# Attention edge loop regrouped from batches to pairs: query expansion, clip and exponential, and the step order of PE, ACT and DVE

A Trainium2 kernel in raw Bass, reviewed for correctness before it was run.

## The reference

~~~python
import numpy as np
import jax
import jax.numpy as jnp
def _softmax(x, axis=-1):
    return jax.nn.softmax(x, axis=axis)
def _gelu(x):
    return jax.nn.gelu(x, approximate=True)
def _silu(x):
    return jax.nn.silu(x)
def _sigmoid(x):
    return jax.nn.sigmoid(x)
def _layernorm(x, axis=-1, eps=1e-05):
    m = jnp.mean(x, axis=axis, keepdims=True)
    v = jnp.var(x, axis=axis, keepdims=True)
    return (x - m) / jnp.sqrt(v + eps)
def _scatter_add(tgt, idx, src, axis=0):
    return tgt.at[idx].add(src)
def _segment_sum(src, seg, n):
    return jax.ops.segment_sum(src, seg, n)
kernel_name = 'mk_gnn_resnorm_d1_gnn_r8_697fc6'
def setup_inputs(seed: int=0):
    np.random.seed(seed)
    _w = jnp.asarray
    def _rec_inputs():
        import jax
        import jax.numpy as jnp
        _gk = jax.random.key(seed)
        x = -0.0003713 + 1 * jax.random.normal(jax.random.fold_in(_gk, 1), (6250, 256), jnp.float32)
        src = jax.random.randint(jax.random.fold_in(_gk, 2), (100000,), 0, 6250, jnp.int32)
        dst = jax.random.randint(jax.random.fold_in(_gk, 3), (100000,), 0, 6250, jnp.int32)
        _o = jnp.argsort(dst, stable=True)
        src = src[_o]
        dst = dst[_o]
        return (x, src, dst)
    x, src, dst = _rec_inputs()
    def _L0_gnn_setup():
        import jax, jax.numpy as jnp
        import numpy as np
        import math
        N_NODES = 6250
        N_EDGES = 200000
        C = 256
        H = 8
        HD = C // H
        def _layernorm(x, g, b, eps=1e-05):
            mu = jnp.mean(x, axis=-1, keepdims=True)
            var = jnp.mean(jnp.square(x - mu), axis=-1, keepdims=True)
            return (x - mu) * jax.lax.rsqrt(var + eps) * g + b
        key = jax.random.key(seed)
        ks = jax.random.split(key, 16)
        s = 0.02
        d = {'feat': jax.random.normal(ks[0], (N_NODES, C), jnp.float32), 'edge_src': jax.random.randint(ks[1], (N_EDGES,), 0, N_NODES), 'edge_dst': jax.random.randint(ks[2], (N_EDGES,), 0, N_NODES), 'Wq': jax.random.normal(ks[3], (C, C), jnp.float32) * s, 'bq': jnp.zeros((C,), jnp.float32), 'Wk': jax.random.normal(ks[4], (C, C), jnp.float32) * s, 'bk': jnp.zeros((C,), jnp.float32), 'Wv': jax.random.normal(ks[5], (C, C), jnp.float32) * s, 'bv': jnp.zeros((C,), jnp.float32), 'Wp': jax.random.normal(ks[6], (C, C), jnp.float32) * s, 'bp': jnp.zeros((C,), jnp.float32), 'ln_g': jnp.ones((C,), jnp.float32), 'ln_b': jnp.zeros((C,), jnp.float32), 'W1': jax.random.normal(ks[7], (4 * C, C), jnp.float32) * s, 'b1': jnp.zeros((4 * C,), jnp.float32), 'W2': jax.random.normal(ks[8], (C, 4 * C), jnp.float32) * s, 'b2': jnp.zeros((C,), jnp.float32)}
        return d
    _L0_gnn_all = _L0_gnn_setup()
    _L0_gnn_in = {k: v for k, v in _L0_gnn_all.items() if k in ('Wq', 'bq', 'Wk', 'bk', 'Wv', 'bv', 'Wp', 'bp', 'ln_g', 'ln_b', 'W1', 'b1', 'W2', 'b2')}
    del _L0_gnn_all
    return {'x': x, 'src': src, 'dst': dst, 'L0_gnn_Wq': _L0_gnn_in['Wq'], 'L0_gnn_bq': _L0_gnn_in['bq'], 'L0_gnn_Wk': _L0_gnn_in['Wk'], 'L0_gnn_bk': _L0_gnn_in['bk'], 'L0_gnn_Wv': _L0_gnn_in['Wv'], 'L0_gnn_bv': _L0_gnn_in['bv'], 'L0_gnn_Wp': _L0_gnn_in['Wp'], 'L0_gnn_bp': _L0_gnn_in['bp'], 'L0_gnn_ln_g': _L0_gnn_in['ln_g'], 'L0_gnn_ln_b': _L0_gnn_in['ln_b'], 'L0_gnn_W1': _L0_gnn_in['W1'], 'L0_gnn_b1': _L0_gnn_in['b1'], 'L0_gnn_W2': _L0_gnn_in['W2'], 'L0_gnn_b2': _L0_gnn_in['b2']}
def reference(x, src, dst, L0_gnn_Wq, L0_gnn_bq, L0_gnn_Wk, L0_gnn_bk, L0_gnn_Wv, L0_gnn_bv, L0_gnn_Wp, L0_gnn_bp, L0_gnn_ln_g, L0_gnn_ln_b, L0_gnn_W1, L0_gnn_b1, L0_gnn_W2, L0_gnn_b2):
    import jax
    import jax.numpy as jnp
    def _L0_gnn_ref(feat, edge_src, edge_dst, Wq, bq, Wk, bk, Wv, bv, Wp, bp, ln_g, ln_b, W1, b1, W2, b2):
        import jax, jax.numpy as jnp
        import numpy as np
        import math
        N_NODES = 6250
        N_EDGES = 200000
        C = 256
        H = 8
        HD = C // H
        def _layernorm(x, g, b, eps=1e-05):
            mu = jnp.mean(x, axis=-1, keepdims=True)
            var = jnp.mean(jnp.square(x - mu), axis=-1, keepdims=True)
            return (x - mu) * jax.lax.rsqrt(var + eps) * g + b
        n = feat.shape[0]
        q = (feat @ Wq.T + bq).reshape(n, H, HD)
        k = (feat @ Wk.T + bk).reshape(n, H, HD)
        v = (feat @ Wv.T + bv).reshape(n, H, HD)
        score = jnp.einsum('ehd,ehd->eh', q[edge_dst], k[edge_src])
        score = jnp.clip(score / math.sqrt(HD), -10.0, 10.0)
        smax = jax.ops.segment_max(score, edge_dst, num_segments=n)
        smax = jnp.where(jnp.isfinite(smax), smax, 0.0)
        ex = jnp.exp(score - smax[edge_dst])
        den = jax.ops.segment_sum(ex, edge_dst, num_segments=n)
        alpha = ex / den[edge_dst]
        wv = jax.ops.segment_sum(alpha[:, :, None] * v[edge_src], edge_dst, num_segments=n).reshape(n, C)
        y = wv @ Wp.T + bp
        x = feat + y
        h = _layernorm(x, ln_g, ln_b)
        h = jax.nn.gelu(h @ W1.T + b1, approximate=False) @ W2.T + b2
        return x + h
    x = _layernorm(x + _L0_gnn_ref(x, src, dst, L0_gnn_Wq, L0_gnn_bq, L0_gnn_Wk, L0_gnn_bk, L0_gnn_Wv, L0_gnn_bv, L0_gnn_Wp, L0_gnn_bp, L0_gnn_ln_g, L0_gnn_ln_b, L0_gnn_W1, L0_gnn_b1, L0_gnn_W2, L0_gnn_b2), axis=-1)
    return x
_drawn_inputs = setup_inputs
def setup_inputs(seed=0):
    import zlib
    import numpy as np
    out = dict(_drawn_inputs(seed))
    spreads = {'L0_gnn_bq': (0.0, 0.8),
     'L0_gnn_bk': (0.0, 0.8),
     'L0_gnn_bv': (0.0, 0.504),
     'L0_gnn_bp': (0.0, 0.1),
     'L0_gnn_ln_g': (1.0, 0.6),
     'L0_gnn_ln_b': (0.0, 0.8),
     'L0_gnn_b1': (0.0, 0.485),
     'L0_gnn_b2': (0.0, 0.1)}
    factors = {'L0_gnn_Wq': 8.0, 'L0_gnn_Wk': 8.0, 'L0_gnn_Wv': 4.196, 'L0_gnn_Wp': 2.694}
    for name, (base, spread) in spreads.items():
        noise = np.random.default_rng([zlib.crc32(name.encode()), seed]).standard_normal(out[name].shape)
        drawn = base * np.exp(spread * noise) if base else spread * noise
        out[name] = jnp.asarray(drawn.astype(out[name].dtype))
    for name, factor in factors.items():
        out[name] = (out[name] * factor).astype(out[name].dtype)
    return out
~~~

## The kernel before

This version passed the check below.

Parts that the change does not touch are left out, as marked.

~~~python
import concourse.bass as bass
from concourse import mybir
from contextlib import ExitStack
P = 128
C, H = 256, 8
HD = C // H
HIDDEN = 4 * C
KC = C // P
FC = HIDDEN // P
ACC = C + H
KVW = 2 * C + H
TILES = 4
SLOTS = 8
HALF_TURN = SLOTS // 2
HALF = 16
WIN = 32
PAUSE = 64
WINDOW_STARTS = (0, 10, 25, 41)
PAIR_TILES = 2 * TILES
STORE_ROWS = 80
FIRST_OUT = WIN
CLIP = 10.0
SCALE = float(HD) ** -0.5
EPS = 1e-5
ROOT_SHARE = float(C) ** -0.5
ROOT_STEPS = 3 + 3 + 5 + 1
NORM_STEPS = 2 + ROOT_STEPS
ROOT_MAGIC = float(0x5F3759DF)
NO_NODE = 1 << 20
SB = 2 * P
X_SLOTS = 9
ST_SLOTS = 4
EARLY_Q = 2
CHECK_FROM = 3
CHECK_STEPS = 13
BIAS_SPLIT = (14, 16, 18)
X_TILE = TILES - 1
X_FIRST = 3
X_ODD = 7
X_SLOT = 7
EX_COL = 0
IOTA_COL = 2 * TILES * H
GENERAL_STEPS = 15 + FC + 2 * NORM_STEPS
def configure(nodes, edges):
# ... lines 45 to 47 left out
    NODES, EDGES = nodes, edges
    HALVES = -(-edges // (P * HALF))
    BATCHES = HALVES * HALF // TILES
    PAIRS = BATCHES // 2
    TURNS = -(-(BATCHES + 3) // SLOTS)
    LOOPED = max(TURNS - 7, 0) // 2
    LOOP_FROM = 6 if LOOPED else TURNS - 1
    X_TURN = 2 if LOOPED else TURNS
    X_EARLY = X_FIRST + X_ODD
    X_TILES = [(0, 0, 3), (0, 1, 2), (0, 1, 3)]
    X_TILES += [divmod(2 * p + 5, SLOTS) + (X_TILE,) for p in range(X_ODD)]
    X_TILES += [(turn, X_SLOT, X_TILE) for turn in range(TURNS) if x_turn(turn)]
    EDGE_COLS = BATCHES * TILES
    FULL_TILES, REST = divmod(edges, P)
    UNITS = max(-(-(nodes + STORE_ROWS) // SB), EARLY_Q)
    Q_UNITS = EARLY_Q + TURNS - 1
    Q_CHECKED = (PAIRS - 2) // 4
    ROWS = UNITS * SB
    KV_HALVES = sum(kv_halves(u) for u in range(UNITS))
    SUPERBLOCKS = -(-nodes // SB)
    FIRST_ROWS = nodes - (SUPERBLOCKS - 1) * SB
    WINDOWS = -(-nodes // P)
    CHECKED = PAIRS // 4
    LAST_TILES = FULL_TILES - (PAIRS - 1) * PAIR_TILES
def kv_halves(u):
    return 1 if u * SB + P >= NODES else 2
def x_turn(turn):
    return not isinstance(turn, int) or X_TURN <= turn < LOOP_FROM + 2 * LOOPED
def x_early(turn, i):
# ... lines 77 to 92 left out
def gnn_program(nc, xT, x, x_src, w_qkvT, b_kv, wpT, b_rows, ln_gb, w1T, b1, w2T, edge_src, edge_dst, edge_dstT,
                bases, out):
    f32, f32r, i32 = mybir.dt.float32, mybir.dt.float32r, mybir.dt.int32
    ALU, ACT, AX = mybir.AluOpType, mybir.ActivationFunctionType, mybir.AxisListType
    kv_dram = nc.dram_tensor("kv_rows", [KV_HALVES * P, 2 * C], f32).ap()
    q_dram = nc.dram_tensor("q_rows", [Q_UNITS * SB, 2 * C], f32r).ap()
    q_rows_dram = q_dram.bitcast(f32)
    agg_dram = nc.dram_tensor("agg_rows", [ROWS, ACC], f32).ap()
    ctx, early = ExitStack(), ExitStack()
    with ctx:
        def sb(name, shape, dt=f32, stack=ctx):
            return stack.enter_context(nc.sbuf_tensor(name, shape, dt))
        def sem(name):
            return ctx.enter_context(nc.semaphore(name))
# ... lines 107 to 183 left out
        quad = ctx.enter_context(nc.psum_tensor("quad", [P, 4, 512], f32))
        bank4 = ctx.enter_context(nc.psum_tensor("bank4", [P, 512], f32))
        bank5 = ctx.enter_context(nc.psum_tensor("bank5", [P, 512], f32))
        bank6 = ctx.enter_context(nc.psum_tensor("bank6", [P, 512], f32))
        bank7 = ctx.enter_context(nc.psum_tensor("bank7", [P, 512], f32))
# ... lines 189 to 444 left out
        def inverse_roots(tiles, step):
# ... lines 446 to 458 left out
            step(nc.vector.scalar_tensor_tensor(shift, mv[:, tiles, 0:1], -1.0, y, ALU.mult, ALU.mult))
        def scale_rows(to, rows, first, tiles=range(2)):
            for a in tiles:
                last = nc.scalar.activation(to[:, a], rows[:, a], ACT.Identity, scale=root[:, first + a, 0:1],
                                            bias=root[:, first + a, 5:6])
            return last
        def norm_rows(to, rows, first):
            for a in range(2):
                last = nc.vector.tensor_scalar(to[:, a], rows[:, a], mv[:, first + a, 0:1],
# ... lines 468 to 484 left out
        def _(sp):
# ... lines 486 to 489 left out
            def load_unit(u):
                if u >= X_SLOTS:
                    sp.wait_ge(s_xlo, u - X_SLOTS + 1)
                    sp.wait_ge(s_xq, min(u - X_SLOTS + 1, EARLY_Q))
                sp.dma_start(xT_sb[:, u % X_SLOTS], xT[:, u * SB:(u + 1) * SB].rearrange("(k p) n -> p k n", p=P))\
                    .then_inc(s_x[u % X_SLOTS], 16)
            def load_destination_rows(turn, t):
                cols = bass.ds(turn * (SLOTS * P) + t * (HALF_TURN * P), HALF_TURN * P)
                sp.dma_start(dst_rows[:, t], edge_dstT[:, cols]).then_inc(s_drow[t], 16)
            load_weight(0)
            load_unit(0)
# ... lines 501 to 510 left out
            for u in range(UNITS):
# ... lines 512 to 515 left out
                if u + X_SLOTS < UNITS:
                    load_unit(u + X_SLOTS)
                if u == min(BIAS_SPLIT[2], UNITS - 1):
                    sp.wait_ge(s_bias, 2)
                    sp.dma_start(bias_rows[1:2].bitcast(f32), bias_lo[:].bitcast(f32)).then_inc(s_lo, 16)
# ... lines 521 to 526 left out
                sp.wait_ge(s_qb, EARLY_Q + e + 1)
                sp.dma_start(q_rows_dram[e * SB:(e + 1) * SB, :].rearrange("(a p) n -> p a n", p=P),
                             unit_parts(early_q[e]))\
                    .then_inc(s_qst, 16)
            def pair_base(p):
                sp.sem_inc(s_gate_sp, 1)
                return sp.value_load(bases_sb[0:1, bass.ds(p, 1)], min_val=0, max_val=NODES - 1)
            def load_q_windows(p, slot):
                if exists(p - 4, PAIRS):
                    sp.wait_ge(s_qe, 2 * p - 6)
                base = pair_base(p)
                for i in range(TILES):
                    sp.dma_start(row_parts(qwin[WIN * i:WIN * (i + 1), slot]),
                                 q_rows_dram[bass.ds(base + WINDOW_STARTS[i], WIN), :])\
                        .then_inc(s_qwin[slot], 16)
            def load_next_rows(turn, t):
                sp.wait_ge(s_ohT, 4 * turn + 2 * t + 2)
                sp.sem_inc(s_gate_sp, 1)
                load_destination_rows(turn + 1, t)
            def load_sources(turn, parity, t):
                for b in range(4):
                    sp.wait_ge(s_kv[4 * t + b], kv_done(turn, 4 * t + b))
                    sp.sem_inc(s_gate_sp, 1)
                buffer = 2 * parity + t
                sp.dma_start(src_sb[:, buffer], edge_src[:, bass.ds((2 * turn + (4 + t)) * HALF, HALF)])\
                    .then_inc(s_src[buffer], 16)
            def load_q_unit(turn):
                if exists(turn - 1, Q_UNITS - EARLY_Q):
# ... lines 555 to 650 left out
            for a in range(2):
                sp.wait_ge(f_out, SUPERBLOCKS + a)
                first = (last - 1) * SB + FIRST_ROWS + a * P
                sp.dma_start(out[first:first + P, :], y_out[:, a]).then_inc(f_st, 16)
            sp.wait_ge(f_st, 16 * (SUPERBLOCKS + 1))
            def general():
                sp.sem_inc(g_turn, 1)
                def window(w):
                    sp.wait_ge(g_turn, w * (HALVES * HALF) + 1)
                    sp.sem_inc(s_gate_sp, 1)
                    sp.dma_start(row_parts(qwin[:, 0]), q_rows_dram[bass.ds(w * P, P), :]).then_inc(g_q, 16)
                def group(n, g):
                    sp.wait_ge(g_turn, n * HALF + 1)
# ... lines 664 to 686 left out
        def _(pool):
# ... lines 688 to 711 left out
            for k in range(len(X_TILES)):
                pool.wait_ge(s_mm, min(4 + 14 * k // 9, KV_HALVES))
                nc.gpsimd.indirect_dma_start(
                    out=x_rows(k), out_offset=None, in_=x,
# ... lines 716 to 726 left out
            def edges(turn, r, parity):
                for i in range(SLOTS):
# ... lines 729 to 732 left out
                    if i % 4 == 0:
                        pool.wait_ge(s_src[buffer], 16 * (r + 1))
                    if exists(n - SLOTS, BATCHES):
                        pool.wait_ge(s_part, n - SLOTS + 1)
                        pool.sem_inc(s_gate_pool, 1)
                    if exists(n - 2, BATCHES):
# ... lines 739 to 741 left out
                    for t in range(tiles):
                        col = (i % 4) * TILES + t
                        gather_rows(kv[:, i, t, 0:2 * C], src_sb[:, buffer, col:col + 1]).then_inc(s_kv[i], 16)
                        pause(i % 2, t, t == tiles - 1)
            turns(pool, edges)
            def general():
                def group(n, g):
                    pool.wait_ge(g_src, 16 * (n + 1))
                def tile(m, n, i):
                    pool.wait_ge(g_turn, m + 1)
                    pool.sem_inc(s_gate_pool, 1)
                    gather_rows(kv[:, 0, 0, 0:2 * C], src_sb[:, 0, i:i + 1]).then_inc(g_kv[i], 16)
                general_tiles(pool, group_start=group, tile=tile)
            on_general(pool, general)
        @block.tensor
        def _(pe):
# ... lines 758 to 776 left out
            for u in range(UNITS):
                if u:
                    pe.wait_ge(s_xlo, u + 1)
                for a in range(kv_halves(u)):
# ... lines 781 to 783 left out
                    if n == 0:
                        first_rows(quad[:, 0, :]).then_inc(s_mm, 1)
                        continue
                    split_matmul(quad[:, n % 4, :], [(
# ... lines 788 to 790 left out
            def early_units():
# ... lines 792 to 795 left out
                for e in range(EARLY_Q):
                    n = KV_HALVES + e
                    pe.wait_ge(s_kvb, n - 3)
                    bias_twice(quad[:, n % 4], BQ)
                    for a in range(2):
                        rows = quad[:, n % 4, a * C:(a + 1) * C]
                        for k in range(KC):
                            last = nc.tensor.matmul(rows, early_x[e][:, k, a * P:(a + 1) * P], wqkv_in[:, k, 0:C],
                                                    start=False, stop=(a == 1 and k == KC - 1))
                    last.then_inc(s_qm, 1)
                for e in range(EARLY_Q):
                    pe.wait_ge(s_qb, e + 1)
                    subtract_rounded(quad[:, (KV_HALVES + e) % 4], early_q[e]).then_inc(s_qm, 1)
            def merge(p, slot):
                pe.wait_ge(s_stc, p + 1)
                pe.wait_ge(s_csel, p + 1)
                nc.tensor.matmul(bank4[:, 0:ACC], place[:, slot % 2], staged[:, slot % 2], start=True, stop=True)\
                    .then_inc(s_mrg, 1)
            def q_rows(n, slot, p, uses):
                pe.wait_ge(s_qwin[slot // 2], 64 * uses)
                pe.wait_ge(s_ohT, p + 1)
                if exists(n - 1, BATCHES):
                    pe.wait_ge(s_prod, n)
                cols = slice(slot % 2 * P, (slot % 2 + 1) * P)
                for part in range(2):
                    for i in range(TILES):
                        rows = slice(WIN * i, WIN * (i + 1))
                        last = nc.tensor.matmul(quad[:, i, 0:C], onehotT[rows, slot // 2, cols],
                                                qwin[rows, slot // 2, part], start=(part == 0), stop=(part == 1))
                last.then_inc(s_qe, 1)
            def sums(n, slot, p):
                pe.wait_ge(s_ev, n + 1)
                if slot % 2 == 0 and exists(p - 1, PAIRS):
                    pe.wait_ge(s_accc, p)
                for i in range(TILES):
                    last = nc.tensor.matmul(bank4[WIN * i:WIN * (i + 1), 0:ACC],
                                            onehot[:, slot // 2, TILES * (slot % 2) + i, :], kv[:, slot, i, C:KVW],
                                            start=(slot % 2 == 0 and (i > 0 or not exists(p - 1, PAIRS))),
                                            stop=(slot % 2 == 1), skip_group_check=(i == 0))
# ... lines 835 to 849 left out
            def project_x(k, columns, bank=bank7):
                pe.wait_ge(s_xgTc, k + 1)
                bias_matmul(bank[:], BKV)
                for j in range(KC):
                    last = nc.tensor.matmul(bank[:], columns[:, j], wqkv_in[:, j, C:3 * C], start=False,
                                            stop=(j == KC - 1))
                last.then_inc(s_xkvm, 1)
            def first_x_tiles():
                pe.wait_ge(s_xe, 16 * X_EARLY)
                transpose_x(0, x_rows(0), bank7, 0)
                transpose_x(1, x_rows(1), bank7, SB)
                transpose_x(2, x_rows(2), bank4, 0)
                project_x(0, hT[:, :, 0:P])
                pe.wait_ge(s_xgTc, X_FIRST)
                project_x(1, hT[:, :, P:SB], bank4)
                pe.wait_ge(s_qb, 2 * EARLY_Q)
                q_rows(0, 0, 0, 1)
                pe.wait_ge(s_xkv, 1)
                project_x(2, xgT)
            def transpose_wv(s):
                pe.wait_ge(f_wv, s + 1)
                if exists(s + 1, Q_UNITS - EARLY_Q):
                    pe.wait_ge(f_qb, 2 * s + 4)
                if exists(s - 2, SUPERBLOCKS):
                    pe.wait_ge(f_z, s - 1)
                wv_transposes().then_inc(f_wvT, 1)
            def project_out(s):
                pe.wait_ge(f_wvTc, s + 1)
                if isinstance(s, int) and s == 0:
                    pe.wait_ge(s_wp, 16)
                out_projection().then_inc(f_y, 1)
# ... lines 881 to 885 left out
            def ffn1(s, pair):
# ... lines 887 to 891 left out
                ffn1_pair(pair).then_inc(f_f1, 1)
            def ffn2(s, part):
                if part == 0 and isinstance(s, int) and s == 0:
                    pe.wait_ge(s_w2, 32)
                if part == 0:
                    pe.wait_ge(f_gelu, s + 1)
                    if exists(s + 1, SUPERBLOCKS):
                        pe.wait_ge(f_x2, s + 2)
                    else:
                        pe.wait_ge(f_z, s)
                last = ffn2_part(F2_PARTS[part])
                if part == 2:
                    last.then_inc(f_f2, 1)
            def edges(turn, r, parity):
                for i in range(SLOTS):
                    n = SLOTS * turn + i
                    if exists(n + 1, BATCHES):
                        q_rows(n + 1, (i + 1) % SLOTS, 4 * turn + (i + 1) // 2, turn + (i + 1) // SLOTS + 1)
                    if i % 2 == 0 and exists(4 * turn + i // 2 - 2, PAIRS):
                        merge(4 * turn + i // 2 - 2, (i // 2 + 2) % 4)
                    if i != 5:
                        node_steps(turn, i)
                    if exists(n - 2, BATCHES):
                        sums(n - 2, (i - 2) % SLOTS, 4 * turn + (i - 2) // 2)
                    if i == 5:
                        node_steps(turn, i)
            def last_ffn1(s, pair, bank):
                pe.wait_ge(f_hT, s + 1)
                ffn1_pair(pair, quad[:, bank]).then_inc(f_f1, 1)
            def node_steps(turn, i):
                ends = isinstance(turn, int) and turn == TURNS - 1
                if i <= 3 and exists(turn - 2, SUPERBLOCKS):
                    ffn1(turn - 2, i)
                early_x = x_early(turn, i)
                if early_x and i % 2 == 0:
                    pe.wait_ge(s_xkv, early_x)
                    transpose_x(early_x, x_rows(early_x))
                if early_x and i % 2 == 1:
                    project_x(early_x, xgT)
                if i + 3 == X_SLOT and x_turn(turn):
                    if exists(turn - 2, SUPERBLOCKS):
                        pe.wait_ge(f_ev, 4 * (turn - 1))
                    k = x_index(turn, X_SLOT)
                    pe.wait_ge(s_xrow, k - X_EARLY + 1)
                    transpose_x(k, distance)
# ... lines 937 to 955 left out
            pe.wait_ge(s_chk, 8)
            nc.tensor.transpose(bank6[0:1, 0:P], margins[:, 4:5], ident[:]).then_inc(s_chkT, 1)
            pe.wait_ge(s_iota, 1)
            first_x_tiles()
# ... lines 960 to 962 left out
            pe.wait_ge(f_gelu, s - 1)
            pe.wait_ge(s_prod, BATCHES)
            ffn2_part(range(FC), quad[:, 1]).then_inc(f_f2, 1)
            pe.wait_ge(f_wv, s + 1)
            pe.wait_ge(s_accc, PAIRS)
# ... lines 968 to 982 left out
            for pair in range(4):
                last_ffn1(s, pair, (2, 3, 0, 1)[pair])
            pe.wait_ge(s_ev, BATCHES)
            pe.wait_ge(f_x2, s + 1)
            for a, bank in enumerate((bank5, bank6)):
# ... lines 988 to 995 left out
            def general():
                def tile(m, n, i):
                    pe.wait_ge(g_oh, m + 1)
                    nc.tensor.transpose(bank4[:, 0:P], distance[:, 0:P], ident[:]).then_inc(g_ohT, 1)
                    pe.wait_ge(g_ohTc, m + 1)
                    nc.tensor.matmul(quad[:, 0, 0:C], onehotT[:, 0, 0:P], qwin[:, 0, 0], start=True, stop=False)
# ... lines 1002 to 1027 left out
        def _(act):
# ... lines 1029 to 1040 left out
            for u in range(1, UNITS):
                x_high(u)
                for e in range(EARLY_Q):
                    if u == min(e + 2, UNITS - 1):
                        nc.scalar.activation(early_x[e], xT_sb[:, e], ACT.Copy).then_inc(s_xq, 1)
                if u == min(BIAS_SPLIT[0], UNITS - 1):
                    act.wait_ge(s_rows, 16 * 3)
                    nc.scalar.activation(bias_rows[0:1], bias_in[:], ACT.Copy).then_inc(s_bias, 1)
            def transposed_onehots(p, slot, uses):
                act.wait_ge(s_drow[slot // 2], 16 * uses)
                if exists(p - 1, PAIRS):
                    act.wait_ge(s_ohT, p)
                nc.scalar.activation(distance[:], dst_rows[:, slot // 2, slot % 2 * 2 * P:(slot % 2 + 1) * 2 * P],
                                     ACT.Abs, bias=minus_start[:, bass.ds(p, 1)]).then_inc(s_dist, 1)
                act.wait_ge(s_dist, p + 1)
                if exists(p - 4, PAIRS):
                    act.wait_ge(s_qe, 2 * p - 6)
                nc.scalar.activation(onehotT[:, slot], distance[:], ACT.Relu, scale=-1.0, bias=one_col[:])                    .then_inc(s_ohT, 1)
            def exponent(n, slot):
                act.wait_ge(s_clip, n + 1)
                if exists(n - 1, BATCHES):
                    act.wait_ge(s_ev, n)
                first = EX_COL + slot % 2 * TILES * H
                nc.scalar.activation(bank5[:, first:first + TILES * H], clipped[:, slot % 2], ACT.Exp, scale=SCALE)
                nc.scalar.activation(kv[:, slot, :, 2 * C:KVW],
                                     clipped[:, slot % 2].rearrange("p (i h) -> p i h", h=H),
                                     ACT.Exp, scale=SCALE).then_inc(s_exp, 1)
            def stage(p, slot):
                act.wait_ge(s_part, 2 * p + 2)
                if exists(p - 2, PAIRS):
                    act.wait_ge(s_mrg, p - 1)
                nc.scalar.activation(staged[:, slot % 2], bank4[:, 0:ACC], ACT.Copy).then_inc(s_stc, 1)
            def copy_sums(p, slot):
                act.wait_ge(s_mrg, p + 1)
                if exists(p - 2, PAIRS):
                    act.wait_ge(s_aggst, 16 * (p - 1))
                nc.scalar.activation(acc_sb[:, slot % 2], bank4[:, 0:ACC], ACT.Copy).then_inc(s_accc, 1)
            def select_carry(p, slot):
                nc.scalar.activation(place[:, slot % 2, 0:1], carry_all[:, bass.ds(p, 1)], ACT.Copy).then_inc(s_csel, 1)
            def copy_q(turn):
# ... lines 1081 to 1099 left out
            def copy_x_kv(k, batch, tile, bank=bank7):
                turn, i = batch
                act.wait_ge(s_xkvm, k + 1)
                if exists(turn - 1, TURNS):
                    act.wait_ge(s_part, SLOTS * (turn - 1) + i + 1)
                nc.scalar.activation(kv[:, i, tile, 0:2 * C], bank[:], ACT.Copy).then_inc(s_xkv, 1)
            def first_x_tiles():
                act.wait_ge(s_xgT, 2)
# ... lines 1108 to 1116 left out
                for k, (turn, i, tile) in enumerate(X_TILES[0:X_FIRST]):
                    copy_x_kv(k, (turn, i), tile, (bank7, bank4, bank7)[k])
            def row_moments(rows, first, steps):
                tiles = slice(first, first + 2)
                for a in range(2):
# ... lines 1122 to 1137 left out
            def x2_moments(turn):
                act.wait_ge(f_x2, turn)
                row_moments(x2, 0, 2 * (moments_done(turn) - 1))
            def norm_h(c):
                act.wait_ge(f_ln, ROOT_STEPS * (c + 1))
                if exists(c - 1, SUPERBLOCKS):
# ... lines 1144 to 1170 left out
            def last_gelus(s):
                act.wait_ge(f_f2, s)
                for f in range(FC):
                    act.wait_ge(f_f1, 4 * s + f // 2 + 1)
                    nc.scalar.activation(hid[:, f], quad[:, (2, 3, 0, 1)[f // 2], f % 2 * SB:(f % 2 + 1) * SB],
                                         ACT.Gelu, bias=b1_sb[:, f:f + 1]).then_inc(f_tail, 1)
            def node_steps(turn, i):
                ends = isinstance(turn, int) and turn == TURNS - 1
                early_x = x_early(turn, i)
                if early_x and i % 2 == 1:
                    copy_x_kv(early_x, X_TILES[early_x][0:2], X_TILE)
                if i + 1 == X_SLOT and x_turn(turn):
                    copy_x_kv(x_index(turn, X_SLOT), (turn, X_SLOT), X_TILE)
                if i == 2 and exists(turn, Q_UNITS - EARLY_Q):
                    copy_q(turn)
                if i == 3 and exists(turn, Q_UNITS - EARLY_Q):
                    copy_q_rest(turn)
                if i + 4 == X_SLOT and x_turn(turn):
                    copy_x_rows(turn)
                if early_x and i % 2 == 0:
                    copy_x_columns(early_x)
                if i + 3 == X_SLOT and x_turn(turn):
                    copy_x_columns(x_index(turn, X_SLOT))
                if i <= 3 and exists(turn - 2, SUPERBLOCKS):
                    ffn1_bias(turn - 2, i)
# ... lines 1196 to 1199 left out
                if i == 1 and not ends and exists(turn - 3, SUPERBLOCKS):
                    z_moments(turn)
                if i == 5 and not ends and exists(turn - 1, SUPERBLOCKS):
                    x2_moments(turn)
                if i == 7 and not ends and exists(turn - 1, SUPERBLOCKS):
                    scale_h(turn - 1)
                if i == 7 and exists(turn - 3, SUPERBLOCKS):
                    norm_out(turn - 1)
            def edges(turn, r, parity):
                for i in range(SLOTS):
                    n = SLOTS * turn + i
                    if exists(n - 1, BATCHES):
                        exponent(n - 1, (i - 1) % SLOTS)
                    done = 4 * turn + i // 2 - 2
                    if i % 2 == 0 and exists(done, PAIRS):
                        copy_sums(done, (i // 2 + 2) % 4)
                    if i % 2 == 0 and exists(done + 1, PAIRS):
                        select_carry(done + 1, (i // 2 + 3) % 4)
                    if isinstance(turn, int) and n == BATCHES:
                        gelu(SUPERBLOCKS - 3, range(FC // 2))
                    node_steps(turn, i)
                    if i % 2 == 1 and exists(done + 1, PAIRS):
                        stage(done + 1, (i // 2 + 3) % 4)
                    if isinstance(turn, int) and n == BATCHES + 1:
                        gelu(SUPERBLOCKS - 3, range(FC // 2, FC))
                    if i % 2 == 0 and exists(4 * turn + i // 2 + 2, PAIRS):
                        transposed_onehots(4 * turn + i // 2 + 2, (i // 2 + 2) % 4, turn + i // 4 + 1)
                    if i == 6 and exists(turn - 1, SUPERBLOCKS):
                        norm_h(turn - 1)
            act.wait_ge(s_const, 9)
            nc.scalar.activation(minus_ident[:], ident[:], ACT.Copy, scale=-1.0)
            act.wait_ge(s_kvb, KV_HALVES)
            for part in range(2):
                for e in range(EARLY_Q):
                    act.wait_ge(s_qm, EARLY_Q * part + e + 1)
                    nc.scalar.activation(early_q[e][:, :, part], q_of(quad[:, (KV_HALVES + e) % 4]), ACT.Copy)\
                        .then_inc(s_qb, 1)
            nc.scalar.activation(bank5[:, IOTA_COL:IOTA_COL + WIN], iota_row[:, 0:WIN], ACT.Copy).then_inc(s_iota, 1)
            act.wait_ge(s_start, 1)
            act.wait_ge(s_rise, 2)
# ... lines 1240 to 1259 left out
            def general():
                def tile(m, n, i):
                    act.wait_ge(g_ohT, m + 1)
                    nc.scalar.activation(onehotT[:, 0, 0:P], bank4[:, 0:P], ACT.Copy).then_inc(g_ohTc, 1)
                    act.wait_ge(g_clip, m + 1)
                    nc.scalar.activation(kv[:, 0, 0, 2 * C:KVW], clipped[:, 0, 0:H], ACT.Exp, scale=SCALE)\
# ... lines 1266 to 1282 left out
        def _(dve):
# ... lines 1284 to 1319 left out
            def check_step(k):
# ... lines 1321 to 1334 left out
                if k == 2:
                    nc.vector.tensor_scalar(minus_start[:], bases_sb[:, 0:PAIRS], place_row[:], -1.0,
                                            ALU.add, ALU.mult).then_inc(s_start, 1)
                    nc.vector.tensor_tensor(base_rise[:], bases_sb[:, 1:PAIRS + 1], bases_sb[:, 0:PAIRS],
                                            ALU.subtract).then_inc(s_rise, 1)
# ... lines 1340 to 1375 left out
            def set_flag():
# ... lines 1377 to 1382 left out
                nc.vector.tensor_tensor(slack[:, PAIRS + CHECKED:PAIRS + CHECKED + Q_CHECKED], q_ends[:],
                                        bases_sb[0:1, 5:PAIRS:4], ALU.subtract).then_inc(s_chk, 1)
                nc.vector.tensor_reduce(least[:, 0:1], bank6[0:1, 0:P], AX.X, ALU.min).then_inc(s_chk, 1)
                dve.wait_ge(s_chk, 10)
                nc.vector.tensor_reduce(least[:, 1:2], slack[:], AX.X, ALU.min).then_inc(s_chk, 1)
                dve.wait_ge(s_chk, 11)
                nc.vector.tensor_tensor(least[:, 2:3], least[:, 0:1], least[:, 1:2], ALU.min).then_inc(s_chk, 1)
                dve.wait_ge(s_chk, 12)
                nc.vector.tensor_scalar(general_flag[:], least[:, 2:3], 0.0, None, ALU.is_lt).then_inc(s_flag, 1)
# ... lines 1392 to 1401 left out
            for u in range(UNITS):
                add_biases(u)
                if u + 2 < UNITS:
                    x_low(u + 2)
                if u == min(BIAS_SPLIT[1], UNITS - 1):
                    dve.wait_ge(s_bias, 1)
                    nc.vector.tensor_tensor(bias_lo[:], bias_in[:], bias_rows[0:1].bitcast(f32), ALU.subtract)\
                        .then_inc(s_bias, 1)
                for k in range(CHECK_STEPS):
                    if u == min(CHECK_FROM + k, UNITS - 1):
                        check_step(k)
            def onehots(p, slot):
                if exists(p - 1, PAIRS):
                    dve.wait_ge(s_exp, 2 * p - 1)
                if exists(p - 4, PAIRS):
                    dve.wait_ge(s_part, 2 * p - 6)
                nc.vector.tensor_tensor(onehot[:, slot],
                                        dloc[:, bass.ds(p * PAIR_TILES, PAIR_TILES)].unsqueeze(2)
                                        .broadcast_to([P, PAIR_TILES, WIN]),
                                        bank5[:, IOTA_COL:IOTA_COL + WIN].unsqueeze(1)
                                        .broadcast_to([P, PAIR_TILES, WIN]),
                                        ALU.is_equal)
            def products(n, slot, turn):
                dve.wait_ge(s_kv[slot], kv_done(turn, slot) - 16 * (TILES - gathered(n)))
                if x_tiles(turn, slot):
                    dve.wait_ge(s_xkv, x_index(turn, slot) + 1)
                dve.wait_ge(s_qe, n + 1)
                if exists(n - 2, BATCHES):
                    dve.wait_ge(s_score, n - 1)
                nc.vector.tensor_tensor(prod[:, slot % 2].rearrange("p (i c) -> p i c", c=C), kv[:, slot, :, 0:C],
                                        quad[:, :, 0:C], ALU.mult).then_inc(s_prod, 1)
            def scores(n, slot):
                dve.wait_ge(s_prod, n + 1)
                if exists(n - 2, BATCHES):
                    dve.wait_ge(s_clip, n - 1)
                nc.vector.tensor_reduce(score[:, slot % 2], prod[:, slot % 2].rearrange("p (h d) -> p h d", d=HD),
                                        AX.X, ALU.add).then_inc(s_score, 1)
            def clip(n, slot):
                dve.wait_ge(s_score, n + 1)
                if exists(n - 2, BATCHES):
                    dve.wait_ge(s_exp, n - 1)
                nc.vector.tensor_scalar(clipped[:, slot % 2], score[:, slot % 2], CLIP / SCALE, -CLIP / SCALE,
                                        ALU.min, ALU.max).then_inc(s_clip, 1)
            def weight(n, slot):
                dve.wait_ge(s_exp, n + 1)
                first = EX_COL + slot % 2 * TILES * H
                nc.vector.tensor_tensor(kv[:, slot, :, C:2 * C].rearrange("p i (h d) -> p i h d", d=HD),
                                        kv[:, slot, :, C:2 * C].rearrange("p i (h d) -> p i h d", d=HD),
                                        bank5[:, first:first + TILES * H].rearrange("p (i h) -> p i h", h=H)
                                        .unsqueeze(3).broadcast_to([P, TILES, H, HD]),
                                        ALU.mult).then_inc(s_ev, 1)
            def normalise(s):
                dve.wait_ge(f_agg, 16 * (s + 1))
                if exists(s - 1, SUPERBLOCKS):
# ... lines 1456 to 1506 left out
            def norm_roots(c):
                inverse_roots(norm_tiles(c), norm_step(c, [0]))
            def node_steps(turn, i):
                ends = isinstance(turn, int) and turn == TURNS - 1
                if i == 1 and exists(turn - 2, SUPERBLOCKS):
                    residual_twice(turn - 2)
                if i == 3 and exists(turn - 1, SUPERBLOCKS):
                    normalise(turn - 1)
                if i == 5 and exists(turn - 1, SUPERBLOCKS):
                    residual(turn - 1)
                if i == 5 and ends:
                    norm_moments(turn - 1)
                if i == 6 and exists(turn - 1, SUPERBLOCKS):
                    if not ends:
                        dve.wait_ge(f_mom, moments_done(turn))
                    norm_roots(turn - 1)
            def edges(turn, r, parity):
                for i in range(SLOTS):
                    n = SLOTS * turn + i
                    if exists(n - 1, BATCHES):
                        clip(n - 1, (i - 1) % SLOTS)
                    if exists(n, BATCHES):
                        products(n, i, turn)
                    if i % 2 == 0 and exists(4 * turn + i // 2, PAIRS):
                        onehots(4 * turn + i // 2, i // 2)
                    if exists(n - 2, BATCHES):
                        weight(n - 2, (i - 2) % SLOTS)
                    node_steps(turn, i)
                    if exists(n, BATCHES):
                        scores(n, i)
                    if i == 0 and exists(turn - 3, SUPERBLOCKS):
                        output(turn - 3)
            dve.wait_ge(s_iota, 1)
            set_flag()
            turns(dve, edges)
            s = SUPERBLOCKS - 1
            normalise(s)
            output(s - 2, quad[:, 1])
            residual_twice(s - 1)
            residual(s, last_x)
            norm_moments(s)
            norm_roots(s)
# ... lines 1549 to 1553 left out
            dve.wait_ge(f_xx, s + 1)
            for a, bank in enumerate((bank5, bank6)):
                tiles = slice(2 + a, 3 + a)
                dve.wait_ge(f_f2, s + 1 + a)
                nc.vector.tensor_tensor(z[:, a], bank[:, 0:C], xx[:, a], ALU.add).then_inc(f_z, 1)
# ... lines 1559 to 1561 left out
            def general():
# ... lines 1563 to 1579 left out
                def tile(m, n, i):
# ... lines 1581 to 1590 left out
                    nc.vector.tensor_scalar(clipped[:, 0, 0:H], score[:, 0, 0:H], CLIP / SCALE, -CLIP / SCALE,
                                            ALU.min, ALU.max).then_inc(g_clip, 1)
                    dve.wait_ge(g_exp, m + 1)
                    nc.vector.tensor_tensor(kv[:, 0, 0, C:2 * C].rearrange("p (h d) -> p h d", d=HD),
                                            kv[:, 0, 0, C:2 * C].rearrange("p (h d) -> p h d", d=HD),
                                            kv[:, 0, 0, 2 * C:KVW].unsqueeze(2).broadcast_to([P, H, HD]),
                                            ALU.mult).then_inc(g_ev, 1)
                    dve.wait_ge(g_acc, m + 1)
                    nc.vector.tensor_tensor(acc_sb[:, 0], acc_sb[:, 0], bank5[:, 0:ACC], ALU.add)\
# ... lines 1600 to 1632 left out
def kernel(**inputs):
# ... lines 1634 to 1667 left out
    for name, v in arrays.items():
        args.append(nc.dram_tensor(name, v.shape, mybir.dt.from_np(v.dtype), kind="ExternalInput").ap())
    args.append(nc.dram_tensor("out", (NODES, C), mybir.dt.float32, kind="ExternalOutput").ap())
# ... lines 1671 to 1674 left out
~~~

## The change

The edge loop handled query rows, clipping and exponentials once per batch of four tiles. This version handles them once per pair of batches, using the unused upper half of each `quad` bank for the pair's second batch and one wide clip and one wide pair of Exp activations per pair. The `s_qe`, `s_clip` and `s_exp` counters become pair counters. PE, ACT and DVE are reordered so that one loop step is one pair, which saves instructions and semaphore waits.

~~~diff
--- before.py
+++ after.py
@@ -532,9 +532,9 @@
                 sp.sem_inc(s_gate_sp, 1)
                 return sp.value_load(bases_sb[0:1, bass.ds(p, 1)], min_val=0, max_val=NODES - 1)
             def load_q_windows(p, slot):
                 if exists(p - 4, PAIRS):
-                    sp.wait_ge(s_qe, 2 * p - 6)
+                    sp.wait_ge(s_qe, p - 3)
                 base = pair_base(p)
                 for i in range(TILES):
                     sp.dma_start(row_parts(qwin[WIN * i:WIN * (i + 1), slot]),
                                  q_rows_dram[bass.ds(base + WINDOW_STARTS[i], WIN), :])\
@@ -810,19 +810,20 @@
                 pe.wait_ge(s_stc, p + 1)
                 pe.wait_ge(s_csel, p + 1)
                 nc.tensor.matmul(bank4[:, 0:ACC], place[:, slot % 2], staged[:, slot % 2], start=True, stop=True)\
                     .then_inc(s_mrg, 1)
-            def q_rows(n, slot, p, uses):
-                pe.wait_ge(s_qwin[slot // 2], 64 * uses)
+            def q_rows(p, buffer, uses):
+                pe.wait_ge(s_qwin[buffer], 64 * uses)
                 pe.wait_ge(s_ohT, p + 1)
-                if exists(n - 1, BATCHES):
-                    pe.wait_ge(s_prod, n)
-                cols = slice(slot % 2 * P, (slot % 2 + 1) * P)
-                for part in range(2):
-                    for i in range(TILES):
-                        rows = slice(WIN * i, WIN * (i + 1))
-                        last = nc.tensor.matmul(quad[:, i, 0:C], onehotT[rows, slot // 2, cols],
-                                                qwin[rows, slot // 2, part], start=(part == 0), stop=(part == 1))
+                if exists(p - 1, PAIRS):
+                    pe.wait_ge(s_prod, 2 * p)
+                for b in range(2):
+                    for part in range(2):
+                        for i in range(TILES):
+                            rows = slice(WIN * i, WIN * (i + 1))
+                            last = nc.tensor.matmul(quad[:, i, b * C:(b + 1) * C],
+                                                    onehotT[rows, buffer, b * P:(b + 1) * P],
+                                                    qwin[rows, buffer, part], start=(part == 0), stop=(part == 1))
                 last.then_inc(s_qe, 1)
             def sums(n, slot, p):
                 pe.wait_ge(s_ev, n + 1)
                 if slot % 2 == 0 and exists(p - 1, PAIRS):
@@ -862,9 +863,9 @@
                 project_x(0, hT[:, :, 0:P])
                 pe.wait_ge(s_xgTc, X_FIRST)
                 project_x(1, hT[:, :, P:SB], bank4)
                 pe.wait_ge(s_qb, 2 * EARLY_Q)
-                q_rows(0, 0, 0, 1)
+                q_rows(0, 0, 1)
                 pe.wait_ge(s_xkv, 1)
                 project_x(2, xgT)
             def transpose_wv(s):
                 pe.wait_ge(f_wv, s + 1)
@@ -902,20 +903,19 @@
                 last = ffn2_part(F2_PARTS[part])
                 if part == 2:
                     last.then_inc(f_f2, 1)
             def edges(turn, r, parity):
-                for i in range(SLOTS):
-                    n = SLOTS * turn + i
-                    if exists(n + 1, BATCHES):
-                        q_rows(n + 1, (i + 1) % SLOTS, 4 * turn + (i + 1) // 2, turn + (i + 1) // SLOTS + 1)
-                    if i % 2 == 0 and exists(4 * turn + i // 2 - 2, PAIRS):
-                        merge(4 * turn + i // 2 - 2, (i // 2 + 2) % 4)
-                    if i != 5:
-                        node_steps(turn, i)
-                    if exists(n - 2, BATCHES):
-                        sums(n - 2, (i - 2) % SLOTS, 4 * turn + (i - 2) // 2)
-                    if i == 5:
-                        node_steps(turn, i)
+                for j in range(HALF_TURN):
+                    p = 4 * turn + j
+                    if exists(p + 1, PAIRS):
+                        q_rows(p + 1, (j + 1) % 4, turn + (j + 1) // 4 + 1)
+                    if exists(p - 2, PAIRS):
+                        merge(p - 2, (j + 2) % 4)
+                    node_steps(turn, 2 * j)
+                    for b in range(2):
+                        if exists(p - 1, PAIRS):
+                            sums(2 * p - 2 + b, (2 * j - 2 + b) % SLOTS, p - 1)
+                    node_steps(turn, 2 * j + 1)
             def last_ffn1(s, pair, bank):
                 pe.wait_ge(f_hT, s + 1)
                 ffn1_pair(pair, quad[:, bank]).then_inc(f_f1, 1)
             def node_steps(turn, i):
@@ -1053,18 +1053,18 @@
                 nc.scalar.activation(distance[:], dst_rows[:, slot // 2, slot % 2 * 2 * P:(slot % 2 + 1) * 2 * P],
                                      ACT.Abs, bias=minus_start[:, bass.ds(p, 1)]).then_inc(s_dist, 1)
                 act.wait_ge(s_dist, p + 1)
                 if exists(p - 4, PAIRS):
-                    act.wait_ge(s_qe, 2 * p - 6)
+                    act.wait_ge(s_qe, p - 3)
                 nc.scalar.activation(onehotT[:, slot], distance[:], ACT.Relu, scale=-1.0, bias=one_col[:])                    .then_inc(s_ohT, 1)
-            def exponent(n, slot):
-                act.wait_ge(s_clip, n + 1)
-                if exists(n - 1, BATCHES):
-                    act.wait_ge(s_ev, n)
-                first = EX_COL + slot % 2 * TILES * H
-                nc.scalar.activation(bank5[:, first:first + TILES * H], clipped[:, slot % 2], ACT.Exp, scale=SCALE)
-                nc.scalar.activation(kv[:, slot, :, 2 * C:KVW],
-                                     clipped[:, slot % 2].rearrange("p (i h) -> p i h", h=H),
+            def exponents(p, buffer):
+                act.wait_ge(s_clip, p + 1)
+                if exists(p - 1, PAIRS):
+                    act.wait_ge(s_ev, 2 * p)
+                nc.scalar.activation(bank5[:, EX_COL:EX_COL + 2 * TILES * H],
+                                     clipped[:].rearrange("p b x -> p (b x)"), ACT.Exp, scale=SCALE)
+                nc.scalar.activation(kv[:, 2 * buffer:2 * buffer + 2, :, 2 * C:KVW],
+                                     clipped[:].rearrange("p b (i h) -> p b i h", h=H),
                                      ACT.Exp, scale=SCALE).then_inc(s_exp, 1)
             def stage(p, slot):
                 act.wait_ge(s_part, 2 * p + 2)
                 if exists(p - 2, PAIRS):
@@ -1178,9 +1178,9 @@
                 ends = isinstance(turn, int) and turn == TURNS - 1
                 early_x = x_early(turn, i)
                 if early_x and i % 2 == 1:
                     copy_x_kv(early_x, X_TILES[early_x][0:2], X_TILE)
-                if i + 1 == X_SLOT and x_turn(turn):
+                if i + 2 == X_SLOT and x_turn(turn):
                     copy_x_kv(x_index(turn, X_SLOT), (turn, X_SLOT), X_TILE)
                 if i == 2 and exists(turn, Q_UNITS - EARLY_Q):
                     copy_q(turn)
                 if i == 3 and exists(turn, Q_UNITS - EARLY_Q):
@@ -1205,28 +1205,28 @@
                     scale_h(turn - 1)
                 if i == 7 and exists(turn - 3, SUPERBLOCKS):
                     norm_out(turn - 1)
             def edges(turn, r, parity):
-                for i in range(SLOTS):
-                    n = SLOTS * turn + i
-                    if exists(n - 1, BATCHES):
-                        exponent(n - 1, (i - 1) % SLOTS)
-                    done = 4 * turn + i // 2 - 2
-                    if i % 2 == 0 and exists(done, PAIRS):
-                        copy_sums(done, (i // 2 + 2) % 4)
-                    if i % 2 == 0 and exists(done + 1, PAIRS):
-                        select_carry(done + 1, (i // 2 + 3) % 4)
-                    if isinstance(turn, int) and n == BATCHES:
+                for j in range(HALF_TURN):
+                    p = 4 * turn + j
+                    if exists(p - 1, PAIRS):
+                        exponents(p - 1, (j - 1) % 4)
+                    if exists(p - 2, PAIRS):
+                        copy_sums(p - 2, (j + 2) % 4)
+                    if exists(p - 1, PAIRS):
+                        select_carry(p - 1, (j + 3) % 4)
+                    if isinstance(turn, int) and p == PAIRS:
                         gelu(SUPERBLOCKS - 3, range(FC // 2))
-                    node_steps(turn, i)
-                    if i % 2 == 1 and exists(done + 1, PAIRS):
-                        stage(done + 1, (i // 2 + 3) % 4)
-                    if isinstance(turn, int) and n == BATCHES + 1:
+                    node_steps(turn, 2 * j)
+                    if exists(p + 2, PAIRS):
+                        transposed_onehots(p + 2, (j + 2) % 4, turn + j // 2 + 1)
+                    if j == 3 and exists(turn - 1, SUPERBLOCKS):
+                        norm_h(turn - 1)
+                    node_steps(turn, 2 * j + 1)
+                    if exists(p - 1, PAIRS):
+                        stage(p - 1, (j + 3) % 4)
+                    if isinstance(turn, int) and p == PAIRS:
                         gelu(SUPERBLOCKS - 3, range(FC // 2, FC))
-                    if i % 2 == 0 and exists(4 * turn + i // 2 + 2, PAIRS):
-                        transposed_onehots(4 * turn + i // 2 + 2, (i // 2 + 2) % 4, turn + i // 4 + 1)
-                    if i == 6 and exists(turn - 1, SUPERBLOCKS):
-                        norm_h(turn - 1)
             act.wait_ge(s_const, 9)
             nc.scalar.activation(minus_ident[:], ident[:], ACT.Copy, scale=-1.0)
             act.wait_ge(s_kvb, KV_HALVES)
             for part in range(2):
@@ -1411,40 +1411,41 @@
                     if u == min(CHECK_FROM + k, UNITS - 1):
                         check_step(k)
             def onehots(p, slot):
                 if exists(p - 1, PAIRS):
-                    dve.wait_ge(s_exp, 2 * p - 1)
+                    dve.wait_ge(s_exp, p)
                 if exists(p - 4, PAIRS):
                     dve.wait_ge(s_part, 2 * p - 6)
                 nc.vector.tensor_tensor(onehot[:, slot],
                                         dloc[:, bass.ds(p * PAIR_TILES, PAIR_TILES)].unsqueeze(2)
                                         .broadcast_to([P, PAIR_TILES, WIN]),
                                         bank5[:, IOTA_COL:IOTA_COL + WIN].unsqueeze(1)
                                         .broadcast_to([P, PAIR_TILES, WIN]),
                                         ALU.is_equal)
-            def products(n, slot, turn):
+            def products(n, slot, turn, p):
                 dve.wait_ge(s_kv[slot], kv_done(turn, slot) - 16 * (TILES - gathered(n)))
                 if x_tiles(turn, slot):
                     dve.wait_ge(s_xkv, x_index(turn, slot) + 1)
-                dve.wait_ge(s_qe, n + 1)
+                dve.wait_ge(s_qe, p + 1)
                 if exists(n - 2, BATCHES):
                     dve.wait_ge(s_score, n - 1)
-                nc.vector.tensor_tensor(prod[:, slot % 2].rearrange("p (i c) -> p i c", c=C), kv[:, slot, :, 0:C],
-                                        quad[:, :, 0:C], ALU.mult).then_inc(s_prod, 1)
-            def scores(n, slot):
+                b = slot % 2
+                nc.vector.tensor_tensor(prod[:, b].rearrange("p (i c) -> p i c", c=C), kv[:, slot, :, 0:C],
+                                        quad[:, :, b * C:(b + 1) * C], ALU.mult).then_inc(s_prod, 1)
+            def scores(n, slot, p):
                 dve.wait_ge(s_prod, n + 1)
-                if exists(n - 2, BATCHES):
-                    dve.wait_ge(s_clip, n - 1)
+                if exists(p - 1, PAIRS):
+                    dve.wait_ge(s_clip, p)
                 nc.vector.tensor_reduce(score[:, slot % 2], prod[:, slot % 2].rearrange("p (h d) -> p h d", d=HD),
                                         AX.X, ALU.add).then_inc(s_score, 1)
-            def clip(n, slot):
-                dve.wait_ge(s_score, n + 1)
-                if exists(n - 2, BATCHES):
-                    dve.wait_ge(s_exp, n - 1)
-                nc.vector.tensor_scalar(clipped[:, slot % 2], score[:, slot % 2], CLIP / SCALE, -CLIP / SCALE,
-                                        ALU.min, ALU.max).then_inc(s_clip, 1)
-            def weight(n, slot):
-                dve.wait_ge(s_exp, n + 1)
+            def clip(p):
+                dve.wait_ge(s_score, 2 * p + 2)
+                if exists(p - 1, PAIRS):
+                    dve.wait_ge(s_exp, p)
+                nc.vector.tensor_scalar(clipped[:].rearrange("p b x -> p (b x)"), score[:].rearrange("p b x -> p (b x)"),
+                                        CLIP / SCALE, -CLIP / SCALE, ALU.min, ALU.max).then_inc(s_clip, 1)
+            def weight(n, slot, p):
+                dve.wait_ge(s_exp, p + 1)
                 first = EX_COL + slot % 2 * TILES * H
                 nc.vector.tensor_tensor(kv[:, slot, :, C:2 * C].rearrange("p i (h d) -> p i h d", d=HD),
                                         kv[:, slot, :, C:2 * C].rearrange("p i (h d) -> p i h d", d=HD),
                                         bank5[:, first:first + TILES * H].rearrange("p (i h) -> p i h", h=H)
@@ -1520,23 +1521,25 @@
                     if not ends:
                         dve.wait_ge(f_mom, moments_done(turn))
                     norm_roots(turn - 1)
             def edges(turn, r, parity):
-                for i in range(SLOTS):
-                    n = SLOTS * turn + i
-                    if exists(n - 1, BATCHES):
-                        clip(n - 1, (i - 1) % SLOTS)
-                    if exists(n, BATCHES):
-                        products(n, i, turn)
-                    if i % 2 == 0 and exists(4 * turn + i // 2, PAIRS):
-                        onehots(4 * turn + i // 2, i // 2)
-                    if exists(n - 2, BATCHES):
-                        weight(n - 2, (i - 2) % SLOTS)
-                    node_steps(turn, i)
-                    if exists(n, BATCHES):
-                        scores(n, i)
-                    if i == 0 and exists(turn - 3, SUPERBLOCKS):
+                for j in range(HALF_TURN):
+                    p = 4 * turn + j
+                    if exists(p, PAIRS):
+                        for b in range(2):
+                            products(2 * p + b, 2 * j + b, turn, p)
+                        onehots(p, j)
+                    for b in range(2):
+                        if exists(p - 1, PAIRS):
+                            weight(2 * p - 2 + b, (2 * j - 2 + b) % SLOTS, p - 1)
+                        if exists(p, PAIRS):
+                            scores(2 * p + b, 2 * j + b, p)
+                    if exists(p, PAIRS):
+                        clip(p)
+                    node_steps(turn, 2 * j)
+                    if j == 0 and exists(turn - 3, SUPERBLOCKS):
                         output(turn - 3)
+                    node_steps(turn, 2 * j + 1)
             dve.wait_ge(s_iota, 1)
             set_flag()
             turns(dve, edges)
             s = SUPERBLOCKS - 1
~~~

## The check

The check is the build for the chip, then a run in the instruction-level simulator with its race detector on. The run must end, and the outputs must be finite and agree with the reference within bounds. The ways it can end:

A. it passes
B. a data race: two accesses to the same memory (SBUF, PSUM or DRAM) that nothing orders, a PSUM bank conflict among them
C. a semaphore race: a wait that different increments can meet, or an increment or clear that is not ordered with a wait and can change what the wait sees
D. deadlock or hang: instructions wait on each other for ever, whether the build finds the cycle, the simulator stops, or the run times out
E. NaN or inf turns up in an output or on the way
F. wrong values: finite, but they differ from the reference by more than the check allows
G. a read of memory that was never written or still holds another tile's data, or an access out of bounds
H. the build refuses the kernel: no space, an operand or instruction that the hardware rules do not allow, or a check of the builder such as low-precision accumulation
I. the chip stops the program with an error

## The review, before the run

Sizes: 100000 edges give BATCHES = 196, PAIRS = 98 and TURNS = 25, so there are steps 0..99. The last pair, 97, has products at step 97, weights, sums and stage at 98, and merge and `copy_sums` at 99. Nothing is cut off.

**quad.** `q_rows(p)` fills both halves of four banks and increments `s_qe` once, on the last matmul. It waits `s_prod >= 2*p`, so every product of pair p-1 has read. Products wait `s_qe >= p+1`. PE and DVE never share a bank in time. `b` is the outer loop, so half 0 is closed (`stop` at part 1) before half 1's `start`. By the Trainium skill's PSUM page, `start` clears written-bits over the bank but not data, so half 0 survives. Bank i is written only from row group i. Before pair 0, PE waits `s_qb` for `2 * EARLY_Q`.

**qwin, onehotT.** Both have four buffers. Reuse for pair p needs `q_rows(p-4)` done, which is `s_qe >= p-3`, in SP and ACT alike. `uses` = turn + (j+1)//4 + 1 matches (p+1)//4 + 1.

**bank5.** The Exp output is 64 columns and iota starts at column 64, so there is no overlap. `exponents(p)` waits `s_clip >= p+1` and `s_ev >= 2*p`. `onehots(p)` and both weights of p-1 precede `clip(p)` on DVE and wait `s_exp >= p`. ACT writes and DVE reads therefore alternate.

**clipped, score, prod.** `clip(p)` waits `s_exp >= p` and `s_score >= 2p+2`. `scores` waits `s_clip >= p`. `products` waits `s_score >= n-1`. All are exact.

**kv weight columns.** The two-slot Exp write follows products of both slots, which follow gathers that waited on `s_part`. The view [P,2,4,8] matches on both sides.

**bank4.** sums → stage → merge → `copy_sums` → next sums still holds: `s_part >= 2p+2`, `s_stc`, `s_mrg`, `s_accc >= p`. Carry selection still follows `copy_sums`.

**Cycles in step p.**
- PE: `q_rows(p+1)` needs DVE products(2p+1), which need `q_rows(p)` from the step before.
- PE: `merge(p-2)` needs ACT's stage from step p-1.
- PE: `sums(p-1)` needs weights(p-1), which need `exponents(p-1)` at the head of ACT's step, and `copy_sums(p-2)`, which needs the merge already issued.
- ACT: `stage(p-1)` comes last.
- DVE: node work follows `clip(p)`, so the `s_clip` count that the next exponents wait for is not held by it.

**distance.** ACT uses it for one-hots and for x rows. The order stays: one-hots at j=1, `copy_x_rows` at i=3, PE transpose at i=4, `copy_x_columns` at i=4, then one-hots at j=2.

**x tile of slot 7: least trusted.** Its products now open step 3. Had the copy stayed at i=6, PE's `q_rows` would wait for products, products for `s_xkv`, ACT's copy would sit behind `copy_sums`, and that behind a merge after `q_rows`: a cycle. Moving it to `i + 2 == X_SLOT` breaks this, provided PE's `project_x` for that tile runs by i=5. That call is not shown. The offsets (rows i+4, transpose and columns i+3, old copy i+1) point to i+2. PE's node 5 follows `sums(p-1)`, which does not depend on ACT's node 5, so ACT can wait there. Early tiles use odd slots, and their copies must come from an earlier step, since a same-step copy would already have hung before.

**SP lookahead.** `Q_CHECKED = (PAIRS - 2) // 4` and `bases_sb[0:1, 5:PAIRS:4]` suggest that turn T loads windows 4T+2..4T+5, two ahead. That suffices for `q_rows(p+1)` at the head of step p. The calls are not shown.

**Tail.** BATCHES and BATCHES+1 both fall in step p == PAIRS = 98. The gelu halves stay in the same order around node 4, node 5 and `stage(97)`. The later users of `quad` and bank5 wait on `s_prod` and `s_ev`, which still count batches.

**Numerics.** The arithmetic per element is unchanged.

A 0.80, B 0.05, C 0.01, D 0.09, E 0.01, F 0.02, G 0.01, H 0.01, I 0.00

Forecast: A

## The result

The version passed the check. It also gave the right result on a Trainium2 chip.

## An earlier try

An earlier version of this change deadlocked:

~~~text
DeadlockException: Deadlock detected!
simulate(): machine quiescent with 37 timeline(s) still parked — deadlock:
  core 0 I-3517: parked on SemWait { wait: SyncWait { sync_type: semaphore, id: 182, ant_name: Some("tiles_summed"), wait_mode: sem_ge_imm, wait_value: Some(21), wait_reg: None }, receive_overhead_ns: 8 }
  core 0 I-5454: parked on DeviceAcquire { device: Engine { engine: PE, component: WAIT_STAGE }, role: OTHER, parts: DeviceParts { mask: 65535, mode: 0 } }
  core 0 I-5454: parked on SemWait { wait: SyncWait { sync_type: semaphore, id: 177, ant_name: Some("prod_ready"), wait_mode: sem_ge_imm, wait_value: Some(24), wait_reg: None }, receive_overhead_ns: 29 }
  core 0 I-5455: parked on DeviceAcquire { device: Engine { engine: PE, component: WAIT_STAGE }, role: OTHER, parts: DeviceParts { mask: 65535, mode: 0 } }
  core 0 I-5456: parked on DeviceAcquire { device: Engine { engine: PE, component: WAIT_STAGE }, role: OTHER, parts: DeviceParts { mask: 65535, mode: 0 } }
  core 0 I-5457: parked on DeviceAcquire { device: Engine { engine: PE, component: WAIT_STAGE }, role: OTHER, parts: DeviceParts { mask: 65535, mode: 0 } }
[cut]
~~~

From that version to this one:

~~~diff
--- before.py
+++ after.py
@@ -1173,19 +1173,19 @@
                 for f in range(FC):
                     act.wait_ge(f_f1, 4 * s + f // 2 + 1)
                     nc.scalar.activation(hid[:, f], quad[:, (2, 3, 0, 1)[f // 2], f % 2 * SB:(f % 2 + 1) * SB],
                                          ACT.Gelu, bias=b1_sb[:, f:f + 1]).then_inc(f_tail, 1)
             def node_steps(turn, i):
                 ends = isinstance(turn, int) and turn == TURNS - 1
                 early_x = x_early(turn, i)
                 if early_x and i % 2 == 1:
                     copy_x_kv(early_x, X_TILES[early_x][0:2], X_TILE)
-                if i + 1 == X_SLOT and x_turn(turn):
+                if i + 2 == X_SLOT and x_turn(turn):
                     copy_x_kv(x_index(turn, X_SLOT), (turn, X_SLOT), X_TILE)
                 if i == 2 and exists(turn, Q_UNITS - EARLY_Q):
                     copy_q(turn)
                 if i == 3 and exists(turn, Q_UNITS - EARLY_Q):
                     copy_q_rest(turn)
                 if i + 4 == X_SLOT and x_turn(turn):
                     copy_x_rows(turn)
                 if early_x and i % 2 == 0:
                     copy_x_columns(early_x)
~~~

## Why

**What decided it.** The earlier try differs from this version in one printed line of ACT's `node_steps`: `if i + 1 == X_SLOT and x_turn(turn):` against `if i + 2 == X_SLOT and x_turn(turn):`. The first deadlocked and the second passed, so this line separated hang from pass.

**The deadlock, counted.** PE is parked on `prod_ready` with `wait_value: Some(24)`. The semaphore declarations are left out. By name and value this is `pe.wait_ge(s_prod, 2 * p)` with p = 12, so `q_rows(12)`. It is issued at the head of step p = 11, which is turn 2, j = 3. With 25 turns, LOOPED is 9 and X_TURN is 2, so turn 2 is also the first turn in which `x_turn(turn)` holds and that line runs; the slot-7 x tiles of turns 0 and 1 are early tiles.

In code order within step 11:
- PE issues `q_rows(12)`, then `merge(9)`, then its node steps and sums.
- DVE issues the products of batches 22 and 23.
- In the earlier try, ACT issues `copy_sums(9)`, then node step 6, which held the x copy.

The waits then close a ring:
- `q_rows(12)` needs both products.
- The product of batch 23 waits in `dve.wait_ge(s_xkv, x_index(turn, slot) + 1)` for ACT's copy.
- That copy stood behind `copy_sums(9)`, which waits in `act.wait_ge(s_mrg, p + 1)`.
- `merge(9)` stood behind `q_rows(12)` on PE.

The other printed wait, `tiles_summed` at 21, agrees. After step 10 the sums of batches 0 to 19 are done, and batch 20's sum lies behind `q_rows(12)`. Pool's wait `n - SLOTS + 1` gives 21 for n = 28.

**Why the pass holds.** At i = 5 the copy falls in step 10, one step ahead of the product that needs it. Its own wait on `s_part` is 8 + 7 + 1 = 16, reached in step 8. The old per-batch order tolerated i = 6 because `q_rows(23)`, which stood ahead of `merge(9)` there, waited for products only up to batch 22.

**quad.** `pe.wait_ge(s_prod, 2 * p)` keeps PE out of all four banks until both products of the previous pair have read. A wait of 2p - 1 would let PE write a bank still being read (not run). `b` outside `part` matters too: by the Trainium skill's PSUM page, a starting matmul clears the written-bits of the whole bank in the quadrants it writes. With `part` outermost, half 1's start would make half 0's second part overwrite its first part (not run).

**Counters.** `s_qe`, `s_clip` and `s_exp` now count pairs, and every shown waiter was converted. Had SP kept `2 * p - 6`, then p = 97 would wait for 188 where only 98 increments come (not run).

**bank5.** `exponents(p)` waits `s_ev >= 2 * p`, so both weights of pair p-1 have read. Iota starts at column 64, where the 64 Exp columns end. `clip(p)` follows the weights and one-hots on DVE.

**Not settled by the evidence.** PE's `project_x` for slot 7 and the load order on SP are in left-out lines; only the pass vouches for them. The deadlock text is cut, and no run shows the time gained.

## On a chip

The simulator runs one model of timing, while the Trainium skill's PSUM page says that two engines accessing one bank and quadrant at the same time raise an error and can return wrong data, so the `s_prod` and `s_qe` ordering must hold under the chip's timing too. The stated chip run gave the right result, which closes the question for that run only. Nothing shown covers other sizes or the general path.

## The review in hindsight

The forecast was right, and the deciding step was the one on the slot-7 tile: "Had the copy stayed at i=6, PE's `q_rows` would wait for products, products for `s_xkv`, ACT's copy would sit behind `copy_sums`, and that behind a merge after `q_rows`: a cycle." The earlier try is that case, and its wait value of 24 fits the cycle.

The review also closed the early tiles soundly. They use odd slots and are copied at odd node steps. In the old order a copy in the same batch step would already have hung: `products(n)` would wait for the copy, the copy stood behind `exponent(n - 1)`, and that waited for `weight(n - 2)`, which follows `products(n)` on DVE. So each early copy lies at least two batches, hence one pair, ahead.

The review's open link was PE's `project_x` for slot 7. It was inferred from the spacing of the neighbouring node steps and marked as not shown, which is a fair limit of the text. The chance of 0.09 on deadlock sat on the right place.

## What to carry to other kernels

When a loop step is widened from one item to two, every producer that ran one item ahead may now fall in the same step as its consumer. List the side producers placed by step index, and for each walk the code order of every engine in that step to see whether the producer stands behind something the consumer holds up. Convert each counter together with all its waits, and check one wait value near the end of the loop against the total of increments.
